# A change to a kernel

A Trainium2 kernel in raw Bass. Each change is traced through the code before it is run; then its result is given, and at the end why.

## The inputs

From the reference program:

~~~python
kernel_name = 'mk_gnn_resnorm_d2_gnn_r32_349ee1'
~~~

The reference program's inputs, by name, type and shape:

~~~text
x: float32 [3125, 16]
src: int32 [103125]
dst: int32 [103125]
edge_attr_16: float32 [103125, 16]
L0_gnn_W_tp: float32 [16, 16, 16]
L0_gnn_weight: float32 [16, 16]
L0_gnn_bias: float32 [16]
L1_gnn_kernel: float32 [16, 256]
L1_gnn_bias: float32 [256]
~~~

## The kernel

This version passes the check below. Parts that the changes do not touch are left out, as marked.

~~~python
import concourse.bass as bass
from concourse import mybir
from contextlib import ExitStack
def bass_gnn_resnorm_two_layers(
    nc: bass.Bass,
    x: bass.AP,
    src: bass.AP,
    dst: bass.AP,
    edge_T: bass.AP,
    tp_T: bass.AP,
    weight_T: bass.AP,
    bias0: bass.AP,
    kern: bass.AP,
    bias1: bass.AP,
    out: bass.AP,
):
    BF16 = mybir.dt.bfloat16
    F32, F16, I32, I16 = mybir.dt.float32, mybir.dt.float16, mybir.dt.int32, mybir.dt.int16
    U32 = mybir.dt.uint32
    ALU, ACT, AX = mybir.AluOpType, mybir.ActivationFunctionType, mybir.AxisListType
    ABSMAX = bass.bass_isa.ReduceOp.max
    N, C = x.shape
    E = src.shape[0]
    P = 125
    PF = 128
    T = 25
    BE = P * T
    NB = E // BE
    U = 3
    NJ = NB // U
    CHUNKS = [4, 4, 4, 4, 3, 3, 3]
    START = [sum(CHUNKS[:k]) for k in range(len(CHUNKS))]
    NK = len(CHUNKS)
    CM = max(CHUNKS)
    WIN = 128
    LO = 8
    HI = 392
    S = 32
    NP = HI * LO // S
    A = S // LO
    ACT_TILES = [[2, 1, 2, 1, 1, 1, 1], [3, 2, 2, 2, 2, 2, 2]]
    GATHER = [{1: range(T)}, {0: range(0, 13), 1: range(13, T)}]
    KEPT = [0, 1]
    POOL_SUMS = [5]
    DVE_SUMS = [k for k in range(NK) if k not in POOL_SUMS]
    POOL_ONE_HOTS = [5, 6]
    CR = U * NK
    assert NB * BE == E and NB % U == 0 and (U * NK) % 3 == 0 and NP * S == HI * LO >= N
    EW = BE * C // P
    R = 3 * C
    EXP, ONE = 0x7F800000, 1 << 23
    TOP = (127 + 14 + 127) * ONE
    X1S = float(2 ** 12)
    MSGX = 23
    dst16_d = nc.dram_tensor("dst16_scratch", [NB, BE], I16, kind="Internal").ap()
    w0_d = nc.dram_tensor("window_scratch", [2, NB], F32, kind="Internal").ap()
    xtab_d = [nc.dram_tensor(f"node_parts{l}", [NP * S + WIN, 2 * C], F16, kind="Internal").ap() for l in range(2)]
    nodes_d = nc.dram_tensor("nodes_kept", [NB, P, T * 2 * LO * 2 + 2 * T], F16, kind="Internal").ap()
    hoh_d = nc.dram_tensor("one_hots_kept", [NB, NK, P, HI], F16, kind="Internal").ap()
    ef_d = nc.dram_tensor("edge_parts", [R, E], BF16, kind="Internal").ap()
    ctx = ExitStack()
    with ctx:
        def sb(name, shape, dt):
            return ctx.enter_context(nc.sbuf_tensor(name, shape, dt))
        def sem(name):
            return ctx.enter_context(nc.semaphore(name))
# ... lines 67 to 80 left out
        win = sb("win", [WIN, U, 2 * C], F16)
        dstb = sb("dstb", [WIN, U, BE], I16)
        woh = sb("woh", [WIN, U, BE + PF - P], F16)
        NM = T * 2 * LO * 2
        nodes = sb("nodes", [P, U, NM + 2 * T], F16)
# ... lines 86 to 91 left out
        hoh = sb("hoh", [P, NK, CM, HI], F16)
        habs = sb("habs", [P, 3, max(map(max, ACT_TILES)), HI], F32)
        vst = sb("vst", [P, NK, CM, 2, LO * C], F16)
        PROD, HALF = NK * CM * C * C, 3 * CM * C * C // 2
# ... lines 96 to 101 left out
        mpart = sb("mpart", [P, NK, CM, 2, C], F16)
        est = sb("est", [2 * R + 2, U, BE + PF - P], BF16)
        dstw = est[0:NB, :, :].rearrange("p u n -> p (u n)")
        dst32, dst16 = dstw[:, 0:2 * BE].bitcast(I32), dstw[:, 2 * BE:3 * BE].bitcast(I16)
# ... lines 106 to 140 left out
        ps = ctx.enter_context(nc.psum_tensor("ps", [128, 8, 512], F32))
        acc = ps[:, 0, 0:HI]
        G_SPLIT = 16
        s_in, s_dst, s_wts = sem("s_in"), sem("s_dst"), sem("s_wts")
        s_w0, s_wb, s_d16 = sem("s_w0"), sem("s_wb"), sem("s_d16")
# ... lines 146 to 153 left out
        s_dv = sem("s_dv")
# ... lines 155 to 163 left out
                def slots(name):
                    return [sem(f"{name}{l}_{i}") for i in range(U)]
# ... lines 166 to 199 left out
        L = [Layer(0), Layer(1)]
        def block_done(b):
            return b + (1 + U)
        def slot_free(b):
            return b + 1
        def chunk_done(q):
            return q + (1 + CR)
        def ring_free(q):
            return q + (1 + CR - NK)
        def banks_free(q):
            return q + (1 + CR - 3)
        def blocks_chunks_free(b):
            return b * NK + NK
        def among_done(n, k, some):
            return n * len(some) + (some.index(k) + 1 + len(some))
        def among_free(n, k, some):
            return n * len(some) + (some.index(k) + 1)
        def one_hot_done(n, k):
            return n * len(POOL_ONE_HOTS) + (POOL_ONE_HOTS.index(k) + 1 + U * len(POOL_ONE_HOTS))
        def passes(eng):
            return eng.value_load(npass[0:1, 0:1], min_val=1, max_val=(N + WIN - 1) // WIN)
        def each_block(eng, r, step):
            with eng.Fori(0, NJ - 1) as j:
                for i in range(U):
                    step(j * U + i, r * NB + j * U + i, r * NJ + j, i, U)
            for i in range(U):
                step((NJ - 1) * U + i, r * NB + (NJ - 1) * U + i, r * NJ + (NJ - 1), i, U - 1 - i)
        def over_passes(eng, first, step):
            n = passes(eng)
            with eng.Fori(0, n) as r:
                first(r)
                each_block(eng, r, step)
        block = ctx.enter_context(nc.Block())
        @block.sync
        def _(sp):
# ... lines 235 to 246 left out
            sp.wait_ge(s_cast, 1)
            sp.dma_start(dst16_d, dst16).then_inc(s_d16, 16)
            sp.wait_ge(s_minmax, 1)
            sp.dma_start(w0_d.rearrange("k b -> b k"), w0s[:], allow_slow_non_contiguous=True).then_inc(s_w0, 16)
# ... lines 251 to 259 left out
            sp.dma_start(xtab_d[0][0:NP * S, :].rearrange("(p s) c -> p (s c)", s=S),
                         xpart[:].rearrange("p s k c -> p (s k c)")).then_inc(s_xtab, 16)
            sp.wait_ge(s_d16, 16)
            sp.wait_ge(s_ready, 1)
            sp.wait_ge(s_xtab, 48)
            def load_dst(z, b, n, u, i):
                sp.wait_ge(z.woh_ready, slot_free(n))
                sp.sem_inc(s_sp_waits, 1)
                sp.dma_start(dstb[:, i, :], dst16_d[bass.ds(b, 1), :].broadcast_to([WIN, BE])
                             ).then_inc(z.dst_in[i], 16)
            def load_window(z, b, n, i):
                sp.wait_ge(z.gathered, slot_free(n))
                sp.sem_inc(s_sp_waits, 1)
                row = sp.value_load(wrow[z.l][0:1, bass.ds(b, 1)], min_val=0, max_val=NP * S)
                sp.dma_start(win[:, i, :], xtab_d[z.l][bass.ds(row, WIN), :]).then_inc(z.win_in[i], 16)
            def loads0(b, n, u, i):
                z = L[0]
                load_dst(z, b, n, u, i)
                sp.wait_ge(z.hi_ready, slot_free(n))
                sp.sem_inc(s_sp_waits, 1)
                sp.dma_start(srcr[:, i, :], src.rearrange("(b p t) -> b p t", b=NB, p=P)[bass.ds(b, 1), :, :]
                             .rearrange("o p t -> (o p) t")).then_inc(z.src_in[i], 16)
                sp.wait_ge(z.e_split, slot_free(n))
                sp.wait_ge(z.e_max, slot_free(n))
                sp.sem_inc(s_sp_waits, 1)
                sp.dma_start(efr[:, i, :], edge_T.rearrange("c e -> (c e)").rearrange("(b p n) -> b p n", b=NB, p=P)
                             [bass.ds(b, 1), :, :].rearrange("o p n -> (o p) n")).then_inc(z.ef_in[i], 16)
            def first0(r):
                sp.wait_ge(L[0].rows_ready, r * 2 + 2)
                sp.sem_inc(s_sp_waits, 1)
                for i in range(2):
                    loads0(i, r * NB + i, r * NJ, i)
                    load_window(L[0], i, r * NB + i, i)
            def step0(b, n, u, i, left):
                z = L[0]
                if left >= 2:
                    loads0(b + 2, n + 2, (u + 1 if i else u), (i + 2) % U)
                    load_window(z, b + 2, n + 2, (i + 2) % U)
                sp.wait_ge(z.mask_ready, block_done(n))
                sp.sem_inc(s_sp_waits, 1)
                sp.dma_start(nodes_d[bass.ds(b, 1), :, :].rearrange("o p n -> (o p) n"), nodes[:, i, :]
                             ).then_inc(z.nodes_out[i], 16)
                for k in range(NK):
                    sp.wait_ge(z.hoh_act, chunk_done(n * NK + k))
                    sp.sem_inc(s_sp_waits, 1)
                    sp.dma_start(hoh_d[bass.ds(b, 1), k, :, :].rearrange("o p n -> (o p) n"), hoh[:, k, 0, :]
# ... lines 306 to 318 left out
            def loads1(b, n, u, i):
                load_dst(L[1], b, n, u, i)
                sp.wait_ge(L[1].b_ready, blocks_chunks_free(n))
                sp.sem_inc(s_sp_waits, 1)
                for g in range(2):
                    sp.dma_start(est[R * g:R * (g + 1), i, 0:BE], ef_d[:, bass.ds(b * BE, BE)]
                                 ).then_inc(L[1].edge_in[i], 16)
            def load_nodes(b, n, i):
                sp.wait_ge(L[1].v_ready, blocks_chunks_free(n))
                sp.wait_ge(L[1].hoh_act, blocks_chunks_free(n))
                sp.sem_inc(s_sp_waits, 1)
                sp.dma_start(nodes[:, i, :], nodes_d[bass.ds(b, 1), :, :].rearrange("o p n -> (o p) n")
                             ).then_inc(L[1].nodes_in[i], 16)
            def first1(r):
                sp.wait_ge(L[1].rows_ready, r * 2 + 2)
                sp.sem_inc(s_sp_waits, 1)
                for i in range(2):
                    load_window(L[1], i, r * NB + i, i)
            def step1(b, n, u, i, left):
                z = L[1]
                ahead = b + 2 if left >= 2 else 1 - left
                loads1(ahead, n + 2, (u + 1 if i else u), (i + 2) % U)
                if left >= 2:
                    load_window(z, b + 2, n + 2, (i + 2) % U)
                for k in range(NK):
                    sp.wait_ge(z.scattered, ring_free(n * NK + k))
                    sp.sem_inc(s_sp_waits, 1)
                    sp.dma_start(hoh[:, k, 0, :], hoh_d[bass.ds(b, 1), k, :, :].rearrange("o p n -> (o p) n")
                                 ).then_inc(z.kept_in[k], 16)
                load_nodes(ahead, n + 2, (i + 2) % U)
# ... lines 349 to 357 left out
            cnt = passes(sp)
            for i in range(2):
                sp.wait_ge(L[1].dst_in[i], cnt * (NJ * 16) + 16)
                sp.sem_inc(s_sp_waits, 1)
                sp.wait_ge(L[1].edge_in[i], cnt * (NJ * 32) + 32)
                sp.sem_inc(s_sp_waits, 1)
                sp.wait_ge(L[1].nodes_in[i], cnt * (NJ * 16) + 16)
                sp.sem_inc(s_sp_waits, 1)
            sp.wait_ge(s_y, 1)
            sp.dma_start(out[0:96 * S, :].rearrange("(p s) c -> p s c", s=S), y[0:96, :, :]).then_inc(s_out, 16)
            sp.dma_start(out[96 * S:97 * S, :].rearrange("(p s) c -> p s c", s=S), y[96:97, :, :]).then_inc(s_out, 16)
            sp.dma_start(out[97 * S:N, :].rearrange("(p s) c -> p s c", p=1), y[97:98, 0:N - 97 * S, :]).then_inc(s_out, 16)
            sp.wait_ge(s_out, 48)
        @block.gpsimd
        def _(pool):
            nc.gpsimd.memset(xn[:], 0.0)
            nc.gpsimd.memset(kf[:], 0.0).then_inc(s_pool, 1)
            nc.gpsimd.iota(pcol[:], [[0, 1]], base=0, channel_multiplier=1, allow_small_or_imprecise_dtypes=True)
            nc.gpsimd.iota(iota_hi[:], [[LO, HI]], base=0, channel_multiplier=0, allow_small_or_imprecise_dtypes=True)
            nc.gpsimd.iota(iota_lo[:].rearrange("p (g l) w -> p g l w", g=2), [[0, 2], [1, LO], [0, 2]], base=0, channel_multiplier=0)
            nc.gpsimd.memset(ident[:], 0.0)
            nc.gpsimd.memset(lo_of_p[:], 1.0)
            nc.gpsimd.memset(kw[:], 1.0)
            nc.gpsimd.memset(zeros[:], 0.0).then_inc(s_gp, 1)
            pool.wait_ge(s_gp, 1)
            nc.gpsimd.affine_select(out=ident[:], in_=ident[:], compare_op=ALU.not_equal, fill=1.0, base=0,
                                    pattern=[[-1, 128]], channel_multiplier=1)
            nc.gpsimd.affine_select(out=lo_of_p[:], in_=lo_of_p[:], compare_op=ALU.is_ge, fill=0.0, base=0,
                                    pattern=[[-C, LO]], channel_multiplier=1).then_inc(s_gp, 1)
            nc.gpsimd.affine_select(out=kw[:, 0:1], in_=kw[:, 0:1], compare_op=ALU.is_ge, fill=0.0, base=R - 1,
                                    pattern=[[0, 1]], channel_multiplier=-1).then_inc(s_gp, 1)
# ... lines 389 to 393 left out
            pool.wait_ge(s_pool, 2)
            nc.gpsimd.memset(est[2 * R:2 * R + 2, :, :].rearrange("p u n -> p (u n)").bitcast(I32), 0x3F803F80
                             ).then_inc(s_gp, 1)
            pool.wait_ge(s_gp, 4)
# ... lines 398 to 400 left out
            def move(z, r):
                pool.wait_ge(z.win_in[U - 1], r * (NJ * 16) + NJ * 16)
                pool.sem_inc(s_pool_waits, 1)
                nc.gpsimd.tensor_scalar(wrowf[z.l][:], wrowf[z.l][:], float(WIN), float(NP * S), ALU.add, ALU.min
                                        ).then_inc(z.rows_ready, 1)
                pool.wait_ge(z.rows_ready, r * 2 + 3)
                pool.sem_inc(s_pool_waits, 1)
                nc.gpsimd.tensor_copy(wrow[z.l][:], wrowf[z.l][:]).then_inc(z.rows_ready, 1)
                pool.wait_ge(z.rows_ready, r * 2 + 4)
                pool.sem_inc(s_pool_waits, 1)
            def split_edges(z, b, n, u, i):
# ... lines 412 to 421 left out
                pool.sem_inc(s_pool_waits, 1)
                nc.gpsimd.tensor_tensor(eparts[:, 2, :], er1[:], eparts[:, 1, :], ALU.subtract).then_inc(z.e_split, 1)
                pool.wait_ge(z.e_split, block_done(n))
                pool.sem_inc(s_pool_waits, 1)
                nc.gpsimd.dma_start(
                    ef_d.rearrange("(k c) e -> k (c e)", k=3).rearrange("k (b p n) -> b p k n", b=NB, p=P)
                    [bass.ds(b, 1), :, :, :].rearrange("o p k n -> (o p) k n"), eparts[:]).then_inc(z.ef_out[i], 16)
            def one_hot(z, n, i, k):
                a, t = CHUNKS[k] - 1, START[k] + CHUNKS[k] - 1
                pool.wait_ge(z.hi_ready, block_done(n))
                pool.wait_ge(z.scattered, ring_free(n * NK + k))
                pool.sem_inc(s_pool_waits, 1)
                nc.gpsimd.tensor_scalar(hoh[:, k, a, :], iota_hi[:], hi8[:, i, t:t + 1], None, ALU.is_equal
                                        ).then_inc(z.hoh_pool, 1)
            def halves(q, k, c):
                z, m = L[1], CHUNKS[k]
                pool.wait_ge(z.prod_ready, chunk_done(q))
                pool.wait_ge(z.quart_ready, banks_free(q))
                pool.sem_inc(s_pool_waits, 1)
                nc.gpsimd.tensor_tensor(half[:, c, 0:m, :, :], prod[:, k, 0:m, :, 0:C // 2],
                                        prod[:, k, 0:m, :, C // 2:C], ALU.add).then_inc(z.half_ready, 1)
            def quarters(n, q, k, c):
                z, m = L[1], CHUNKS[k]
                pool.wait_ge(z.half_ready, chunk_done(q))
                if k in POOL_SUMS:
                    pool.wait_ge(z.eighth_ready, among_free(n, k, POOL_SUMS))
                else:
                    pool.wait_ge(z.msg_dve, among_free(n, k, DVE_SUMS))
                pool.sem_inc(s_pool_waits, 1)
                nc.gpsimd.tensor_tensor(quart[:, k, 0:m, :, :], half[:, c, 0:m, :, 0:C // 4],
                                        half[:, c, 0:m, :, C // 4:C // 2], ALU.add).then_inc(z.quart_ready, 1)
            def eighths(n, q, k):
                z, m = L[1], CHUNKS[k]
                pool.wait_ge(z.quart_ready, chunk_done(q))
                pool.wait_ge(z.msg_pool, among_done(n, k, POOL_SUMS) - 1)
                pool.sem_inc(s_pool_waits, 1)
                nc.gpsimd.tensor_tensor(eighth[:, 0:m, :, :], quart[:, k, 0:m, :, 0:2], quart[:, k, 0:m, :, 2:4],
                                        ALU.add).then_inc(z.eighth_ready, 1)
            def messages(n, q, k):
                z, m = L[1], CHUNKS[k]
                pool.wait_ge(z.eighth_ready, among_done(n, k, POOL_SUMS))
                pool.wait_ge(z.ml_ready, ring_free(q))
                pool.sem_inc(s_pool_waits, 1)
                nc.gpsimd.tensor_tensor(msg[:, k, 0:m, :], eighth[:, 0:m, :, 0], eighth[:, 0:m, :, 1],
                                        ALU.add).then_inc(z.msg_pool, 1)
            def lows(q, k, c):
                z = L[1]
                n = CHUNKS[k]
                pool.wait_ge(z.mh_ready, chunk_done(q))
                pool.wait_ge(z.v_ready, ring_free(q))
                pool.sem_inc(s_pool_waits, 1)
                nc.gpsimd.tensor_tensor(mpart[:, k, 0:n, 1, :], msg[:, k, 0:n, :], mpart[:, k, 0:n, 0, :],
                                        ALU.subtract).then_inc(z.ml_ready, 1)
            def layer(z):
                def step(b, n, u, i, left):
                    if not z.l:
                        split_edges(z, b, n, u, i)
                        for k in POOL_ONE_HOTS:
                            one_hot(z, n, i, k)
                    if z.l:
                        for k in range(NK):
                            q, c = n * NK + k, (i * NK + k) % 3
                            n3, k3 = n + (k + 3) // NK, (k + 3) % NK
                            if k + 3 < NK or left:
                                quarters(n3, q + 3, k3, c)
                            if k + 4 < NK or left:
                                halves(q + 4, (k + 4) % NK, (c + 1) % 3)
                            if k3 in POOL_SUMS and (k + 3 < NK or left):
                                eighths(n3, q + 3, k3)
                            if k + 2 < NK or left:
                                lows(q + 2, (k + 2) % NK, (c + 2) % 3)
                            if k3 in POOL_SUMS and (k + 3 < NK or left):
                                messages(n3, q + 3, k3)
                    else:
                        pool.wait_ge(z.ef_out[i], u * 16 + 16)
                        pool.sem_inc(s_pool_waits, 1)
                pool.sem_inc(z.e_split, U)
                pool.sem_inc(z.rows_ready, 2)
                pool.sem_inc(z.hoh_pool, U * len(POOL_ONE_HOTS))
                pool.sem_inc(z.half_ready, CR)
                pool.sem_inc(z.quart_ready, CR)
                pool.sem_inc(z.ml_ready, CR)
                if POOL_SUMS:
                    pool.sem_inc(z.eighth_ready, len(POOL_SUMS))
                    pool.sem_inc(z.msg_pool, len(POOL_SUMS))
                n = passes(pool)
                with pool.Fori(0, n) as r:
                    if z.l:
                        q = r * NB * NK
                        halves(q, 0, 0)
                        halves(q + 1, 1, 1)
                        for k in range(3):
                            if k:
                                halves(q + k + 1, k + 1, (k + 1) % 3)
                            quarters(r * NB, q + k, k, k)
                            if k in POOL_SUMS:
                                eighths(r * NB, q + k, k)
                                messages(r * NB, q + k, k)
                        lows(q, 0, 0)
                        lows(q + 1, 1, 1)
                    each_block(pool, r, step)
                    move(z, r)
            pool.wait_ge(s_wrep, 1)
            layer(L[0])
            pool.sem_inc(s_ef, 1)
            pool.wait_ge(s_em, 1)
            nc.gpsimd.partition_all_reduce(emx[:, 1:2], emx[:, 0:1], 128, ABSMAX).then_inc(s_ema, 1)
            layer(L[1])
        @block.scalar
        def _(act):
            act.wait_ge(s_dst, 16)
            nc.scalar.copy(dst16, dst32).then_inc(s_cast, 1)
            act.wait_ge(s_wrep, 1)
            nc.scalar.copy(wrep[:], ps[:, 2, 0:C * C]).then_inc(s_wrep, 1)
            act.wait_ge(s_ready, 1)
            def copy_gathered(z, n, i):
                act.wait_ge(z.gathered, block_done(n))
                if z.l == 0:
                    act.wait_ge(z.v_ready, blocks_chunks_free(n))
                    nc.scalar.copy(gparts[:, i, :, :].rearrange("p t c -> p (t c)"),
                                   ps[0:P, 1:3, :].rearrange("p a n -> p (a n)")[:, 0:T * 2 * C]).then_inc(z.g_copied, 1)
                else:
                    act.wait_ge(z.prod_ready, blocks_chunks_free(n))
                    nc.scalar.activation(gsum[:, i, :, :], ps[0:P, 1, 0:T * C].rearrange("p (t c) -> p t c", t=T),
                                         ACT.Copy, scale=mscf[0:P, 0:1]).then_inc(z.g_copied, 1)
            def distances(z, n, u, q, k, i, c):
                if k == 0:
                    if z.l:
                        act.wait_ge(z.nodes_in[i], u * 16 + 16)
                    else:
                        act.wait_ge(z.hi_ready, block_done(n))
                act.wait_ge(z.hoh_act, banks_free(q))
                for a in range(ACT_TILES[z.l][k]):
                    t = START[k] + KEPT[z.l] + a
                    ins = nc.scalar.activation(habs[:, c, a, :], iota_hi[:], ACT.Abs, bias=hi8[:, i, t:t + 1],
                                               scale=-1.0)
                ins.then_inc(z.abs_ready, 1)
            def one_hots(z, n, q, k, c):
                m = ACT_TILES[z.l][k]
                act.wait_ge(z.abs_ready, q + 1)
                act.wait_ge(z.scattered, ring_free(q))
                if not z.l:
                    act.wait_ge(z.kept_out[k], n * 16 + 16)
                nc.scalar.activation(hoh[:, k, KEPT[z.l]:KEPT[z.l] + m, :], habs[:, c, 0:m, :], ACT.Relu, bias=1.0, scale=-1.0
                                     ).then_inc(z.hoh_act, 1)
            def highs(n, q, k):
                z, m = L[1], CHUNKS[k]
                if k in POOL_SUMS:
                    act.wait_ge(z.msg_pool, among_done(n, k, POOL_SUMS))
                else:
                    act.wait_ge(z.msg_dve, among_done(n, k, DVE_SUMS))
                act.wait_ge(z.v_ready, ring_free(q))
                nc.scalar.copy(mpart[:, k, 0:m, 0, :], msg[:, k, 0:m, :]).then_inc(z.mh_ready, 1)
            def layer(z):
                act.sem_inc(z.g_copied, U)
                act.sem_inc(z.hoh_act, CR)
                act.sem_inc(z.mh_ready, CR)
                if z.l:
                    act.wait_ge(s_msc, 1)
                def first(r):
                    copy_gathered(z, r * NB, 0)
                    for k in range(2):
                        distances(z, r * NB, r * NJ, r * NB * NK + k, k, 0, k)
                    one_hots(z, r * NB, r * NB * NK, 0, 0)
                    if z.l:
                        for k in range(2):
                            highs(r * NB, r * NB * NK + k, k)
                def step(b, n, u, i, left):
                    for k in range(NK):
                        q, c = n * NK + k, (i * NK + k) % 3
                        if k + 2 < NK:
                            distances(z, n, u, q + 2, k + 2, i, (c + 2) % 3)
                        elif left:
                            distances(z, n + 1, (u + 1 if i == U - 1 else u), q + 2, k + 2 - NK, (i + 1) % U,
                                      (c + 2) % 3)
                        if k + 1 < NK or left:
                            one_hots(z, n + (k + 1) // NK, q + 1, (k + 1) % NK, (c + 1) % 3)
                        if z.l and (k + 2 < NK or left):
                            highs(n + (k + 2) // NK, q + 2, (k + 2) % NK)
                        if k == max(GATHER[z.l]) + (z.l == 0) and left:
                            copy_gathered(z, n + 1, (i + 1) % U)
                over_passes(act, first, step)
            layer(L[0])
            act.wait_ge(L[0].acc_ready, 1)
            nc.scalar.activation(accs[:], acc, ACT.Copy, scale=invf[:, 0:1]).then_inc(s_accs, 1)
            act.wait_ge(s_var, 1)
            nc.scalar.sqrt(st[:, 2, :], st[:, 1, :]).then_inc(s_std, 1)
            layer(L[1])
            act.wait_ge(L[1].acc_ready, 1)
            nc.scalar.activation(accs[:], acc, ACT.Copy, scale=outs[:, 0:1]).then_inc(s_accs, 1)
            act.wait_ge(s_var, 2)
            nc.scalar.sqrt(st[:, 2, :], st[:, 1, :]).then_inc(s_std, 1)
        @block.vector
        def _(dve):
            chain = [0]
            def link(ins):
                chain[0] += 1
                ins.then_inc(s_dv, 1)
                dve.wait_ge(s_dv, chain[0])
            dve.wait_ge(s_dst, 16)
            nc.vector.tensor_reduce(w0s[:, 0:1], dst32, AX.X, ALU.min)
            nc.vector.tensor_reduce(w0s[:, 1:2], dst32, AX.X, ALU.max).then_inc(s_minmax, 1)
            nc.vector.memset(woh[:, :, BE:], 0.0)
            nc.vector.memset(emx[:], 1.0)
            link(nc.vector.memset(mx[:], 1e-20))
            dve.wait_ge(s_in, 11 * 16)
            nc.vector.tensor_reduce(mx[0:NP, 0:1], xn[:].rearrange("p s c -> p (s c)"), AX.X, ALU.max,
                                    apply_absolute_value=True)
            link(nc.vector.tensor_reduce(mx[0:2 * R + 2, 1:2], kf[:], AX.X, ALU.max, apply_absolute_value=True))
            nc.vector.tensor_scalar(mx[:], mx[:], 1e-20, None, ALU.max).then_inc(s_mx, 1)
# ... lines 632 to 637 left out
            def split(values, scale):
                link(nc.vector.tensor_scalar(yd[:], values[:], scale, None, ALU.mult))
                link(nc.vector.tensor_copy(xpart[:, :, 0, :], yd[:]))
                nc.vector.tensor_tensor(xpart[:, :, 1, :], yd[:], xpart[:, :, 0, :], ALU.subtract
                                        ).then_inc(s_xpart, 1)
# ... lines 643 to 665 left out
            def window_one_hot(z, b, n, u, i):
                dve.wait_ge(z.dst_in[i], u * 16 + 16)
                dve.wait_ge(z.gathered, slot_free(n))
                nc.vector.tensor_scalar(woh[:, i, 0:BE], dstb[:, i, :], wnode[z.l][:, bass.ds(b, 1)], None, ALU.is_equal
                                        ).then_inc(z.woh_ready, 1)
            def split_src(z, n, u, i):
                dve.wait_ge(z.src_in[i], u * 16 + 16)
                nc.vector.tensor_single_scalar(
                    lor[:, i, :, :], srcr[:, i, :].bitcast(I16)[:, 0:2 * T:2].unsqueeze(2).broadcast_to([P, T, 2]),
                    LO - 1, ALU.bitwise_and).then_inc(z.lo_ready, 1)
            def masks(z, n, u, i):
                dve.wait_ge(z.hoh_act, blocks_chunks_free(n))
                dve.wait_ge(z.hoh_pool, n * len(POOL_ONE_HOTS) + len(POOL_ONE_HOTS))
                dve.wait_ge(z.lo_ready, n + 1)
                dve.wait_ge(z.nodes_out[i], u * 16 + 16)
                nc.vector.tensor_tensor(hi8[:, i, :], srcr[:, i, :].bitcast(I16)[:, 0:2 * T:2], lor[:, i, :, 0],
                                        ALU.subtract).then_inc(z.hi_ready, 1)
                nc.vector.tensor_tensor(lomask[:, i, :, :, :],
                                        lor[:, i, :, :].unsqueeze(2).broadcast_to([P, T, 2 * LO, 2]),
                                        iota_lo[:].unsqueeze(1).broadcast_to([P, T, 2 * LO, 2]), ALU.is_equal
                                        ).then_inc(z.mask_ready, 1)
            def largest_edge(z, b, n, u, i):
                dve.wait_ge(z.ef_in[i], u * 16 + 16)
                nc.vector.tensor_reduce(em[:, bass.ds(b, 1)], efr[:, i, :], AX.X, ALU.max, apply_absolute_value=True
                                        ).then_inc(z.e_max, 1)
            def one_hots(z, q, k, i, c):
                dve.wait_ge(z.scattered, ring_free(q))
                for a in range(KEPT[z.l] + ACT_TILES[z.l][k], CHUNKS[k] - (not z.l and k in POOL_ONE_HOTS)):
                    t = START[k] + a
                    nc.vector.tensor_scalar(hoh[:, k, a, :], iota_hi[:], hi8[:, i, t:t + 1], None, ALU.is_equal)
            def spread(z, k, i, c, parts):
                t, n = START[k], CHUNKS[k]
                mask = (lomask[:, i, t:t + n, :, :].rearrange("p t (g l) w -> p (t g) l w", g=2).unsqueeze(3)
                        .broadcast_to([P, 2 * n, LO, C // 2, 2]))
                nc.vector.tensor_tensor(
                    vst[:, k, 0:n, :, :].rearrange("p t g (l c w) -> p (t g) l c w", l=LO, w=2),
                    parts.rearrange("p t (g c w) -> p (t g) c w", g=2, w=2).unsqueeze(2)
                    .broadcast_to([P, 2 * n, LO, C // 2, 2]), mask, ALU.mult).then_inc(z.v_ready, 1)
            def products(n, q, k, i, c):
                z = L[1]
                if k == 0:
                    dve.wait_ge(z.g_copied, block_done(n))
                dve.wait_ge(z.b_ready, chunk_done(q))
                dve.wait_ge(z.half_ready, ring_free(q))
                t, m = START[k], CHUNKS[k]
                nc.vector.tensor_tensor(
                    prod[:, k, 0:m, :, :],
                    ps[0:P, 2 + 2 * c:4 + 2 * c, :].rearrange("p a n -> p (a n)")[:, 0:m * C * C]
                    .rearrange("p (t i j) -> p t i j", t=m, i=C),
                    gsum[:, i, t:t + m, :].unsqueeze(2).broadcast_to([P, m, C, C]), ALU.mult).then_inc(z.prod_ready, 1)
            def messages(n, q, k):
                z, m = L[1], CHUNKS[k]
                dve.wait_ge(z.quart_ready, chunk_done(q))
                dve.wait_ge(z.ml_ready, ring_free(q))
                nc.vector.tensor_reduce(msg[:, k, 0:m, :], quart[:, k, 0:m, :, :], AX.X, ALU.add
                                        ).then_inc(z.msg_dve, 1)
            def layer(z):
                dve.sem_inc(z.woh_ready, U)
                dve.sem_inc(z.hi_ready, U)
                dve.sem_inc(z.mask_ready, U)
                dve.sem_inc(z.e_max, U)
                dve.sem_inc(z.v_ready, CR)
                dve.sem_inc(z.prod_ready, CR)
                dve.sem_inc(z.msg_dve, len(DVE_SUMS))
                def step(b, n, u, i, left):
                    u1, i1 = (u + 1 if i == U - 1 else u), (i + 1) % U
                    for k in range(NK):
                        q, c = n * NK + k, (i * NK + k) % 3
                        if k == 5 and left >= 2:
                            window_one_hot(z, b + 2, n + 2, (u + 1 if i else u), (i + 2) % U)
                        if k == 3 and left and not z.l:
                            split_src(z, n + 1, u1, i1)
                        if k == 5 and not z.l:
                            largest_edge(z, b, n, u, i)
                        if k == 0:
                            if z.l:
                                dve.wait_ge(z.nodes_in[i], u * 16 + 16)
                            else:
                                dve.wait_ge(z.mask_ready, block_done(n))
                                dve.wait_ge(z.g_copied, block_done(n))
                        if z.l:
                            if k + 4 < NK:
                                products(n, q + 4, k + 4, i, (c + 1) % 3)
                            elif left:
                                products(n + 1, q + 4, k + 4 - NK, i1, (c + 1) % 3)
                            one_hots(z, q, k, i, c)
                            if (k + 2) % NK in DVE_SUMS and (k + 2 < NK or left):
                                messages(n + (k + 2) // NK, q + 2, (k + 2) % NK)
                            dve.wait_ge(z.ml_ready, chunk_done(q))
                            spread(z, k, i, c, mpart[:, k, 0:CHUNKS[k], :, :].rearrange("p t g c -> p t (g c)"))
                        else:
                            one_hots(z, q, k, i, c)
                            if k == 3 and left:
                                masks(z, n + 1, u1, i1)
                            t = START[k]
                            spread(z, k, i, c, gparts[:, i, t:t + CHUNKS[k], :])
                def first(r):
                    n = r * NB
                    window_one_hot(z, 0, n, r * NJ, 0)
                    window_one_hot(z, 1, n + 1, r * NJ, 1)
                    if not z.l:
                        split_src(z, n, r * NJ, 0)
                        masks(z, n, r * NJ, 0)
                    if z.l:
                        for k in range(4):
                            products(n, n * NK + k, k, 0, k % 3)
                        for k in range(2):
                            if k in DVE_SUMS:
                                messages(n, n * NK + k, k)
                cnt = passes(dve)
                with dve.Fori(0, cnt) as r:
                    first(r)
                    each_block(dve, r, step)
                    nc.vector.tensor_scalar(wnode[z.l][:], wnode[z.l][:], float(WIN), None, ALU.add).then_inc(z.moved, 1)
                    dve.wait_ge(z.moved, r + 1)
            def layer_norm(res, which):
                link(nc.vector.tensor_reduce(st[:, 0, :], y[:], AX.X, ALU.add))
                link(nc.vector.tensor_scalar(st[:, 0, :], st[:, 0, :], 1.0 / C, None, ALU.mult))
                link(nc.vector.tensor_tensor(yd[:], y[:], st[:, 0, :].unsqueeze(2).broadcast_to([NP, S, C]), ALU.subtract))
                link(nc.vector.tensor_tensor(yq[:], yd[:], yd[:], ALU.mult))
                link(nc.vector.tensor_reduce(st[:, 1, :], yq[:], AX.X, ALU.add))
                nc.vector.tensor_scalar(st[:, 1, :], st[:, 1, :], 1.0 / C, 1e-5, ALU.mult, ALU.add).then_inc(s_var, 1)
                dve.wait_ge(s_std, which)
                link(nc.vector.reciprocal(st[:, 3, :], st[:, 2, :]))
                return nc.vector.tensor_tensor(res[:], yd[:], st[:, 3, :].unsqueeze(2).broadcast_to([NP, S, C]), ALU.mult)
            layer(L[0])
            dve.wait_ge(L[0].e_max, U + 1)
            link(nc.vector.tensor_reduce(emx[0:P, 0:1], em[:], AX.X, ALU.max))
            nc.vector.tensor_scalar(emx[:, 0:1], emx[:, 0:1], 1.0, None, ALU.max).then_inc(s_em, 1)
            for a in range(A):
                dve.wait_ge(s_q, a + 1)
                for h in range(4):
                    ins = nc.vector.tensor_tensor(
                        tq[:, 2 * h:2 * h + 2, :, :],
                        ps[0:NP, 2 + h, :].rearrange("p (l u o) -> p l u o", l=2, u=C),
                        xn[:, a * LO + 2 * h:a * LO + 2 * h + 2, :].unsqueeze(3).broadcast_to([NP, 2, C, C]), ALU.mult)
                ins.then_inc(s_qd, 1)
                dve.wait_ge(s_qd, a + 1)
                link(nc.vector.tensor_reduce(yq[:, a * LO:(a + 1) * LO, :], tq.rearrange("p l u o -> p l o u"), AX.X, ALU.add))
            link(nc.vector.tensor_tensor(y[:], xn[:], yq[:], ALU.add))
            link(nc.vector.tensor_tensor(y[:], y[:], b0[:].unsqueeze(1).broadcast_to([NP, S, C]), ALU.add))
            link(layer_norm(xn, 1))
            dve.wait_ge(s_xtab, 48)
            split(xn, X1S)
            dve.wait_ge(s_ema, 1)
            link(nc.vector.tensor_single_scalar(eme[:], emx[:, 1:2].bitcast(I32), EXP, ALU.bitwise_and))
            nc.vector.tensor_scalar(msc[:, 1:2], eme[:], float(MSGX * ONE), None, ALU.add)
            link(nc.vector.tensor_scalar(msc[:, 0:1], eme[:], -1.0, float((254 - MSGX) * ONE), ALU.mult, ALU.add))
            dve.sem_inc(s_msc, 1)
            link(nc.vector.tensor_tensor(outs[:], invf[:, 1:2], mscf[:, 1:2], ALU.mult))
            link(nc.vector.tensor_scalar(outs[:], outs[:], 1.0 / X1S, None, ALU.mult))
            link(nc.vector.memset(est[0:2 * R, :, BE:], 0.0))
            layer(L[1])
            for a in range(A):
                dve.wait_ge(s_q, A + a + 1)
                link(nc.vector.tensor_tensor(y[:, a * LO:(a + 1) * LO, :], xn[:, a * LO:(a + 1) * LO, :],
                                             ps[0:NP, 2 + a, 0:128].rearrange("p (l c) -> p l c", l=LO), ALU.add))
            layer_norm(y, 2).then_inc(s_y, 1)
        @block.tensor
        def _(pe):
            pe.wait_ge(s_wt, 1)
            for u in range(C):
                ins = nc.tensor.matmul(ps[:, 2, u * C:(u + 1) * C], wtr[:, u, :, :].rearrange("w l v -> w (l v)"),
                                       wtt[:], start=True, stop=True)
            ins.then_inc(s_wrep, 1)
            pe.wait_ge(s_ready, 1)
            def gather(z, n, u, i, tiles=range(T)):
                if tiles[0] == 0:
                    pe.wait_ge(z.woh_ready, block_done(n))
                    pe.wait_ge(z.win_in[i], u * 16 + 16)
                    pe.wait_ge(z.g_copied, n + U)
                for t in tiles:
                    edges = woh[:, i, t * P:t * P + PF]
                    if z.l == 0:
                        bank, at = (1, t) if t < G_SPLIT else (2, t - G_SPLIT)
                        ins = nc.tensor.matmul(ps[:, bank, at * 2 * C:(at + 1) * 2 * C], edges, win[:, i, :],
                                               start=True, stop=True)
                    else:
                        for g in range(2):
                            ins = nc.tensor.matmul(ps[:, 1, t * C:(t + 1) * C], edges, win[:, i, g * C:(g + 1) * C],
                                                   start=(g == 0), stop=(g == 1))
                if tiles[-1] == T - 1:
                    ins.then_inc(z.gathered, 1)
            def edge_matrices(z, n, u, q, k, i, c):
                if k == 0:
                    pe.wait_ge(z.edge_in[i], u * 32 + 32)
                pe.wait_ge(z.prod_ready, banks_free(q))
                for a in range(CHUNKS[k]):
                    t = START[k] + a
                    ins = nc.tensor.matmul(ps[:, 2 + 2 * c + a // 2, (a % 2) * C * C:(a % 2 + 1) * C * C],
                                           est[:, i, t * P:t * P + PF], kst[:], start=True, stop=True)
                ins.then_inc(z.b_ready, 1)
            def scatter(z, n, q, k):
                pe.wait_ge(z.v_ready, chunk_done(q))
                pe.wait_ge(z.hoh_act, chunk_done(q))
                if z.l:
                    pe.wait_ge(z.kept_in[k], n * 16 + 16)
                elif k in POOL_ONE_HOTS:
                    pe.wait_ge(z.hoh_pool, one_hot_done(n, k))
                for a in range(CHUNKS[k]):
                    for g in range(2):
                        ins = nc.tensor.matmul(acc, vst[:, k, a, g, :], hoh[:, k, a, :], start=False, stop=False,
                                               skip_group_check=True)
                ins.then_inc(z.scattered, 1)
            def layer(z):
                pe.sem_inc(z.gathered, U)
                pe.sem_inc(z.scattered, CR)
                pe.sem_inc(z.b_ready, CR)
                nc.tensor.matmul(acc, zeros[:, 0:128], zeros[:, 0:HI], start=True, stop=False, skip_group_check=True)
                def first(r):
                    gather(z, r * NB, r * NJ, 0)
                    if z.l:
                        for k in range(5):
                            edge_matrices(z, r * NB, r * NJ, r * NB * NK + k, k, 0, k % 3)
                def step(b, n, u, i, left):
                    u1 = u + 1 if i == U - 1 else u
                    for k in range(NK):
                        q, c = n * NK + k, (i * NK + k) % 3
                        if z.l:
                            if k + 5 < NK:
                                edge_matrices(z, n, u, q + 5, k + 5, i, (c + 2) % 3)
                            elif left:
                                edge_matrices(z, n + 1, u1, q + 5, k + 5 - NK, (i + 1) % U, (c + 2) % 3)
                        if k in GATHER[z.l] and left:
                            gather(z, n + 1, u1, (i + 1) % U, GATHER[z.l][k])
                        scatter(z, n, q, k)
                over_passes(pe, first, step)
                nc.tensor.matmul(acc, zeros[:, 0:128], zeros[:, 0:HI], start=False, stop=True, skip_group_check=True
                                 ).then_inc(z.acc_ready, 1)
            layer(L[0])
            pe.wait_ge(s_accs, 1)
            pe.wait_ge(s_wblk, 1)
            for a in range(A):
                if a:
                    pe.wait_ge(s_qd, a)
                for h in range(4):
                    ins = nc.tensor.matmul(ps[0:NP, 2 + h, :], accs[:, a:HI:A],
                                           wblk.rearrange("p l n -> p (l n)")[:, h * 512:(h + 1) * 512],
                                           start=True, stop=True)
                ins.then_inc(s_q, 1)
            pe.wait_ge(s_qd, A)
            layer(L[1])
            pe.wait_ge(s_accs, 2)
            for a in range(A):
                nc.tensor.transpose(ps[0:NP, 2 + a, 0:128], accs[:, a:HI:A], ident[:]).then_inc(s_q, 1)
def kernel(x, src, dst, edge_attr_16, L0_gnn_W_tp, L0_gnn_weight, L0_gnn_bias, L1_gnn_kernel, L1_gnn_bias):
# ... lines 912 to 929 left out
    for name, a in laid.items():
        a = _np.ascontiguousarray(a)
        arrays[f"in_{name}_dram"] = a
        args.append(nc.dram_tensor(f"in_{name}_dram", a.shape, _mybir.dt.from_np(a.dtype), kind="ExternalInput").ap())
    args.append(nc.dram_tensor("out_0_dram", (3125, 16), _mybir.dt.float32, kind="ExternalOutput").ap())
# ... lines 935 to 938 left out
~~~

## The check

Each version is built for the chip and then run in the instruction-level simulator with its race detector on. The run must end, and the outputs must be finite and agree with the reference within bounds. A version can fail by a data race, a semaphore race, a deadlock, NaN or inf, wrong values, a read of memory that it has not written, or a refusal by the build. The simulator fills memory that was never written with NaN and refuses most reads of bytes that still belong to an earlier tile.

## Change 1, to the kernel above

~~~diff
--- before.py
+++ after.py
@@ -370,6 +370,16 @@
             sp.wait_ge(s_out, 48)
         @block.gpsimd
         def _(pool):
+            for z in L:
+                pool.sem_inc(z.e_split, U)
+                pool.sem_inc(z.rows_ready, 2)
+                pool.sem_inc(z.hoh_pool, U * len(POOL_ONE_HOTS))
+                pool.sem_inc(z.half_ready, CR)
+                pool.sem_inc(z.quart_ready, CR)
+                pool.sem_inc(z.ml_ready, CR)
+                if POOL_SUMS:
+                    pool.sem_inc(z.eighth_ready, len(POOL_SUMS))
+                    pool.sem_inc(z.msg_pool, len(POOL_SUMS))
             nc.gpsimd.memset(xn[:], 0.0)
             nc.gpsimd.memset(kf[:], 0.0).then_inc(s_pool, 1)
             nc.gpsimd.iota(pcol[:], [[0, 1]], base=0, channel_multiplier=1, allow_small_or_imprecise_dtypes=True)
@@ -495,15 +505,6 @@
                     else:
                         pool.wait_ge(z.ef_out[i], u * 16 + 16)
                         pool.sem_inc(s_pool_waits, 1)
-                pool.sem_inc(z.e_split, U)
-                pool.sem_inc(z.rows_ready, 2)
-                pool.sem_inc(z.hoh_pool, U * len(POOL_ONE_HOTS))
-                pool.sem_inc(z.half_ready, CR)
-                pool.sem_inc(z.quart_ready, CR)
-                pool.sem_inc(z.ml_ready, CR)
-                if POOL_SUMS:
-                    pool.sem_inc(z.eighth_ready, len(POOL_SUMS))
-                    pool.sem_inc(z.msg_pool, len(POOL_SUMS))
                 n = passes(pool)
                 with pool.Fori(0, n) as r:
                     if z.l:
@@ -529,6 +530,10 @@
             layer(L[1])
         @block.scalar
         def _(act):
+            for z in L:
+                act.sem_inc(z.g_copied, U)
+                act.sem_inc(z.hoh_act, CR)
+                act.sem_inc(z.mh_ready, CR)
             act.wait_ge(s_dst, 16)
             nc.scalar.copy(dst16, dst32).then_inc(s_cast, 1)
             act.wait_ge(s_wrep, 1)
@@ -573,9 +578,6 @@
                 act.wait_ge(z.v_ready, ring_free(q))
                 nc.scalar.copy(mpart[:, k, 0:m, 0, :], msg[:, k, 0:m, :]).then_inc(z.mh_ready, 1)
             def layer(z):
-                act.sem_inc(z.g_copied, U)
-                act.sem_inc(z.hoh_act, CR)
-                act.sem_inc(z.mh_ready, CR)
                 if z.l:
                     act.wait_ge(s_msc, 1)
                 def first(r):
@@ -613,6 +615,14 @@
             nc.scalar.sqrt(st[:, 2, :], st[:, 1, :]).then_inc(s_std, 1)
         @block.vector
         def _(dve):
+            for z in L:
+                dve.sem_inc(z.woh_ready, U)
+                dve.sem_inc(z.hi_ready, U)
+                dve.sem_inc(z.mask_ready, U)
+                dve.sem_inc(z.e_max, U)
+                dve.sem_inc(z.v_ready, CR)
+                dve.sem_inc(z.prod_ready, CR)
+                dve.sem_inc(z.msg_dve, len(DVE_SUMS))
             chain = [0]
             def link(ins):
                 chain[0] += 1
@@ -720,13 +730,6 @@
                 nc.vector.tensor_reduce(msg[:, k, 0:m, :], quart[:, k, 0:m, :, :], AX.X, ALU.add
                                         ).then_inc(z.msg_dve, 1)
             def layer(z):
-                dve.sem_inc(z.woh_ready, U)
-                dve.sem_inc(z.hi_ready, U)
-                dve.sem_inc(z.mask_ready, U)
-                dve.sem_inc(z.e_max, U)
-                dve.sem_inc(z.v_ready, CR)
-                dve.sem_inc(z.prod_ready, CR)
-                dve.sem_inc(z.msg_dve, len(DVE_SUMS))
                 def step(b, n, u, i, left):
                     u1, i1 = (u + 1 if i == U - 1 else u), (i + 1) % U
                     for k in range(NK):
@@ -823,6 +826,10 @@
             layer_norm(y, 2).then_inc(s_y, 1)
         @block.tensor
         def _(pe):
+            for z in L:
+                pe.sem_inc(z.gathered, U)
+                pe.sem_inc(z.scattered, CR)
+                pe.sem_inc(z.b_ready, CR)
             pe.wait_ge(s_wt, 1)
             for u in range(C):
                 ins = nc.tensor.matmul(ps[:, 2, u * C:(u + 1) * C], wtr[:, u, :, :].rearrange("w l v -> w (l v)"),
@@ -868,9 +875,6 @@
                                                skip_group_check=True)
                 ins.then_inc(z.scattered, 1)
             def layer(z):
-                pe.sem_inc(z.gathered, U)
-                pe.sem_inc(z.scattered, CR)
-                pe.sem_inc(z.b_ready, CR)
                 nc.tensor.matmul(acc, zeros[:, 0:128], zeros[:, 0:HI], start=True, stop=False, skip_group_check=True)
                 def first(r):
                     gather(z, r * NB, r * NJ, 0)
~~~

### Trace

1. Hunks in order.
 - Pool: the credits on `e_split`, `rows_ready`, `hoh_pool`, `half_ready`, `quart_ready`, `ml_ready`, `eighth_ready` and `msg_pool` move for both layers to the head of the stream and leave `layer(z)`.
 - Act: the same for `g_copied`, `hoh_act` and `mh_ready`.
 - Dve: the same for `woh_ready`, `hi_ready`, `mask_ready`, `e_max`, `v_ready`, `prod_ready` and `msg_dve`.
 - Pe: the same for `gathered`, `scattered` and `b_ready`.
 - Amounts are unchanged: U=3, CR=21, and 2, 6, 1 and 6 for the rest. No buffer, shape or operand changes.

2. Counts. Each credit is issued once per layer before and after, by the engine that makes all later increments of that semaphore. For example, only PE increments `scattered`, and only ACT increments `hoh_act`. `chunk_done(0)` is 22, so 21 credits never satisfy a real data wait; `block_done(0)` is 4 against 3 credits. The `slots` helper names semaphores with `{l}`, so the layers do not share those. The rest of `__init__` is left out.

3. The real question is whether a layer 1 credit also served as the statement "this engine has finished layer 0". Previously `dve.sem_inc(z.v_ready, CR)` for L[1] came after all of DVE's layer 0. Each free-wait of layer 1 therefore needs another path.

4. ACT, layer 1. It first passes `act.wait_ge(L[0].acc_ready, 1)`, so every layer 0 scatter is done, and `act.wait_ge(s_msc, 1)`, so DVE is past its layer 0. Its `hoh` write under `ring_free(0)=15` and its `mpart` write under `v_ready` are covered. `gsum` follows a real `gathered` value of 4.

5. DVE, layer 1. It has waited for `s_q` (PE past its layer 0 and ACT past `s_accs`) and for `s_ema`, which Pool produces after `layer(L[0])`. So `woh` under `gathered` at 1, `hoh` under `scattered`, and `prod` under `half_ready` at 15 all start after the other engines' layer 0. This covers scratch that Pool used too, even if it is overlaid.

6. PE, layer 1. `pe.wait_ge(s_qd, A)` closes DVE's reads of banks 2 to 5, and `s_accs` at 1 closes ACT's reads of banks 0, 1 and 2. The early passes are `g_copied` at 3 and `prod_ready` at 19 to 21 for q=0..2; they touch only banks already released. The zeroing `acc` matmul follows ACT's read.

7. Pool, layer 1. `halves(q,0,0)` needs `prod_ready` at 22, a real DVE product. `quarters` follows `half_ready` at 22, and `lows` follows `mh_ready` at 22. All are downstream of DVE's layer 1. Nothing is left open here.

8. SP is the exposed engine: its first layer 1 loads previously waited for these credits. The calls that prefetch n=0 and 1 are left out; the final waits on `range(2)` and `ahead = 1 - left` show that slots 0 and 1 are used. Does `load_nodes` overwrite `nodes` still in use by layer 0? `v_ready` at 7 or 14 now passes at once. In step0 SP waited for `hoh_act` of the last block's last chunk. That ACT instruction waited for `scattered` at `ring_free(q)=q+15`, meaning real scatters through q-7, the last chunk of block NB-2. Those scatters waited for `v_ready` and `hoh_pool`. So DVE's `lomask` and `hi8` reads and Pool's `hi8` reads for slots 0 and 1 are finished. The Trainium skill gives ACT and DVE queues as strict FIFO, so ACT's own `hi8` reads precede too. Only slot 2 can be live, and it is not loaded.

9. `dstb` slots 0 and 1: the last `hoh_act` follows `copy_gathered`, hence `gathered`, hence `woh_ready` from DVE. That chain orders the layer 0 reads. `est`: in the rows that SP loads its early users are `dst32`/`dst16`, closed by `s_minmax` and `s_d16`; DVE's memset touches only columns `BE:`. `ef_d` needs Pool's DMAs complete; `pool.sem_inc(s_ef, 1)` follows them, and its consumer is left out.

10. SP windows and `hoh` loads. `first1` now passes `rows_ready` at 2 early, and `load_window` passes `gathered`. The data in `xtab_d[1]` can exist only after `split(xn, X1S)`, after the layer 0 matmuls. SP's store of it and the wait are left out. If it precedes `first1`, as the data requires, `hoh[:, k, 0, :]` is also released.

11. Layer 0 start. SP is held by `s_ready`, `s_d16` and `s_xtab` at 48. The `e_split` credit formerly came after `pool.wait_ge(s_wrep, 1)`; whether `efr` or `srcr` overlays setup data is left out. The printed lines show no conflict. Pool itself still waits on `s_wrep`.

12. Weighing: the riskiest access is SP's early `load_nodes` into slots 0 and 1, closed by ACT's `act.wait_ge(z.scattered, ring_free(q))` behind `hoh_act`. No printed line yields a deadlock, since credits only arrive sooner. A hidden overlay or hidden SP order could still give a data race. The forecast is a pass, with a race as the alternative.

Verdict before the run: it passes the check (chance of passing: 66 in 100).

### Result

The version failed with a data race.

~~~text
RaceCondition: Single-core race (core 0)
WRITE(est) without proper synchronization with prior op WRITE(est) that updates edge_in1_0 to 16, but this WRITE only waited on edge_in1_0 >= 0. The prior op is SDMA packets on HWDGE queue of SP (qSPDynamicHW) engines 0,1,2,3,4,5,6,7,8,9,10,11,12,13,14,15 (#418 on engine 0).
The two writes touch different bytes of one aligned 4-byte SBUF block, which the hardware read-modify-writes as a unit.
Prior Instruction I-742 :  SP DMACopy out=[dt.bfloat16@est_set:[[9384, 48], [1, 3125]]] in=[dt.bfloat16@edge_parts_set:[[103125, 48], [1, 3125]]] queue=qSPDynamicHW mode=Copy oob_is_err=True cce_op=AluOpType.bypass single_packet=False ant_dge_precooked=True  update:S[edge_in1_0]+=16
Current Instruction I-4789 : DVE Memset wait:S[s_dv]>=36 out=[dt.bfloat16@est_set+3125:[[9384, 96], [3128, 3], [1, 3]]] mode=Const constant=0  update:S[s_dv]++1
~~~

## Trying a fix

I-4789, the memset of `est[0:2 * R, :, BE:]`, is not ordered after edge load I-742, which writes 48 rows of slot 0. Slot 0 ends at bf16 column 3124, byte 6249; the pad starts at byte 6250, so both share bytes 6248 to 6251. Step 9 compared columns, not words. `loads1` calls `load_dst` first, which waits for `woh_ready` at `slot_free(n)`. DVE's layer 1 credit of 3 used to follow the linked memset and held every edge load behind it. Hoisting `dve.sem_inc(z.woh_ready, U)` set off the fault: it opens SP's wait before the memset. The repair tried here puts the memset before those loads. Crediting layer 1 there again also places the loads behind the other engines' layer 0 work, whereas moving the memset would meet the `dst32` and `dst16` overlay.

~~~diff
--- before.py
+++ after.py
@@ -617,5 +617,6 @@
         def _(dve):
             for z in L:
-                dve.sem_inc(z.woh_ready, U)
+                if not z.l:
+                    dve.sem_inc(z.woh_ready, U)
                 dve.sem_inc(z.hi_ready, U)
                 dve.sem_inc(z.mask_ready, U)
@@ -731,4 +732,6 @@
                                         ).then_inc(z.msg_dve, 1)
             def layer(z):
+                if z.l:
+                    dve.sem_inc(z.woh_ready, U)
                 def step(b, n, u, i, left):
                     u1, i1 = (u + 1 if i == U - 1 else u), (i + 1) % U
~~~

`link` makes DVE wait for the memset before it issues the layer 1 credit, so `load_dst` and the edge loads behind it follow. Each layer still gets 3 credits, so no count moves and no deadlock is expected. The other layer 1 credits stay early; SP's loads are likely all behind this first wait, as in `step1`. A left-out load placed ahead of `loads1`, or an overlaid scratch buffer, remains the risk. A pass is likely. Chance of passing: 87 in 100.

The patched version passed the check.

The pass confirms that DVE's layer 1 `woh_ready` credit orders the memset before the edge loads; the patched version was not run on a chip. The patch cures the fault. It gives up one line of the hoist, so the `dstb` loads for layer 1 also wait for DVE's layer 0. That all other early loads sit behind this wait rests on left-out lines. "moving the memset would meet the `dst32` and `dst16` overlay" holds only for a place ahead of their last readers.

## Why change 1 failed

The rule is the message's: an unordered DMA write and engine write to one aligned 4-byte SBUF block race, even when their bytes differ, because the block is read-modify-written as a unit. Before the change, the linked memset came before the credit on DVE. The `b_ready` credit gave no such protection: PE's layer 1 follows `pe.wait_ge(s_qd, A)`, which DVE satisfies before it reaches the memset.

On a chip the harm is unclear. The Trainium skill's SBUF page reports DMAs into SBUF at element-aligned addresses as byte-exact when measured, which does not cover two unordered writers in one word.

The trace in hindsight. Step 9 went wrong in what it drew from "DVE's memset touches only columns `BE:`". The words are true of the columns, but the step assumed that disjoint columns need no ordering and did not compute the boundary. BE is odd and the elements have two bytes, so the boundary is not a multiple of 4.

The step also never asked what ordered SP's first `est` load against that memset. Step 3 had posed the right question, using `v_ready` as its example; applied to `woh_ready`, it would have found the fault. Step 5 named `s_ema` as DVE's guard but did not list the memset between that wait and `layer(L[1])`.

Step 10 offered "If it precedes `first1`" as support without a printed line, so its release of `hoh` is unproved. Step 8's "it is not loaded" is false for slot 2: the first call of `step1`, with n = 0 and i = 0, runs `load_nodes(ahead, n + 2, (i + 2) % U)` into slot 2. Its waits for `v_ready` and `hoh_act` at 21 are both met by the 21 credits, so in the failing version only unprinted SP order could protect that slot. In the patched version `loads1` comes first in that call, and its `woh_ready` wait at 3 needs DVE's credit after layer 0. The recounted thresholds, 22, 15, 19 to 21 and 7 or 14, are right.

To carry over. When initial semaphore credits are hoisted, list each read and write that stood before the old credit on its engine and find what else orders it against the credit's waiters. Check the boundary bytes for a shared 4-byte word even when the columns are disjoint.
